# A change to a kernel

A Trainium2 kernel in raw Bass. Each change is traced through the code before it is run; then its result is given, and at the end why.

## The inputs

From the reference program:

~~~python
kernel_name = 'mk_gnn_resnorm_d1_gnn_r8_119b18'
_drawn_inputs = setup_inputs
def setup_inputs(seed: int=0):
    np.random.seed(seed)
    _w = jnp.asarray
    def _rec_inputs():
        import jax
        import jax.numpy as jnp
        _gk = jax.random.key(seed)
        x = -0.0003713 + 1 * jax.random.normal(jax.random.fold_in(_gk, 1), (12500, 128), jnp.float32)
        _s = jax.random.randint(jax.random.fold_in(_gk, 2), (100000,), 0, 12500, jnp.int32)
        _d = jax.random.randint(jax.random.fold_in(_gk, 3), (100000,), 0, 12500, jnp.int32)
        _loop = jnp.arange(12500, dtype=jnp.int32)
        src = jnp.concatenate([_s, _d, _loop])
        dst = jnp.concatenate([_d, _s, _loop])
        _o = jnp.argsort(dst, stable=True)
        src = src[_o]
        dst = dst[_o]
        edge_type_8 = jax.random.randint(jax.random.fold_in(_gk, 12), (212500,), 0, 8, jnp.int32)
        return (x, src, dst, edge_type_8)
    x, src, dst, edge_type_8 = _rec_inputs()
    def _L0_gnn_setup():
        import jax, jax.numpy as jnp
        import numpy as np
        N_NODES = 12500
        N_EDGES = 75000
        HID = 128
        N_ETYPES = 8
        key = jax.random.key(seed)
        ks = jax.random.split(key, 10)
        s = 1.0 / np.sqrt(HID)
        return {'h': jax.random.normal(ks[0], (N_NODES, HID), dtype=jnp.float32), 'edge_index': jax.random.randint(ks[1], (2, N_EDGES), 0, N_NODES, dtype=jnp.int64), 'edge_type': jax.random.randint(ks[2], (N_EDGES,), 0, N_ETYPES, dtype=jnp.int64), 'message_W': jax.random.uniform(ks[3], (N_ETYPES, HID, HID), jnp.float32, -s, s), 'message_b': jax.random.uniform(ks[4], (N_ETYPES, HID), jnp.float32, -s, s), 'gru_w_ih': jax.random.uniform(ks[5], (3 * HID, HID), jnp.float32, -s, s), 'gru_w_hh': jax.random.uniform(ks[6], (3 * HID, HID), jnp.float32, -s, s), 'gru_b_ih': jax.random.uniform(ks[7], (3 * HID,), jnp.float32, -s, s), 'gru_b_hh': jax.random.uniform(ks[8], (3 * HID,), jnp.float32, -s, s)}
    _L0_gnn_all = _L0_gnn_setup()
    _L0_gnn_in = {k: v for k, v in _L0_gnn_all.items() if k in ('message_W', 'message_b', 'gru_w_ih', 'gru_w_hh', 'gru_b_ih', 'gru_b_hh')}
    del _L0_gnn_all
    return {'x': x, 'src': src, 'dst': dst, 'edge_type_8': edge_type_8, 'L0_gnn_message_W': _L0_gnn_in['message_W'], 'L0_gnn_message_b': _L0_gnn_in['message_b'], 'L0_gnn_gru_w_ih': _L0_gnn_in['gru_w_ih'], 'L0_gnn_gru_w_hh': _L0_gnn_in['gru_w_hh'], 'L0_gnn_gru_b_ih': _L0_gnn_in['gru_b_ih'], 'L0_gnn_gru_b_hh': _L0_gnn_in['gru_b_hh']}
def setup_inputs(seed=0):
    import zlib
    import numpy as np
    out = dict(_drawn_inputs(seed))
    spreads = {}
    factors = {'L0_gnn_gru_b_ih': 4.308, 'L0_gnn_gru_b_hh': 5.666}
    for name, (base, spread) in spreads.items():
        noise = np.random.default_rng([zlib.crc32(name.encode()), seed]).standard_normal(out[name].shape)
        drawn = base * np.exp(spread * noise) if base else spread * noise
        out[name] = jnp.asarray(drawn.astype(out[name].dtype))
    for name, factor in factors.items():
        out[name] = (out[name] * factor).astype(out[name].dtype)
    return out
~~~

## The kernel

This version passes the check below. Parts that the changes do not touch are left out, as marked.

~~~python
from contextlib import ExitStack
import concourse.bass as bass
from concourse import mybir
P = 128
F32 = mybir.dt.float32
BF16 = mybir.dt.bfloat16
I32 = mybir.dt.int32
ALU = mybir.AluOpType
ACT = mybir.ActivationFunctionType
AX = mybir.AxisListType.X
EPS = 1e-5
NEWTON = 3
def gnn_kernel(nc, x, src, dst, etype, w_msg, b_msg, w_ih, w_hh, b_ih, b_hh, out):
    ds = bass.ds
    NODES, HID = x.shape
    EDGES = src.shape[0]
    TYPES = w_msg.shape[0]
# ... lines 18 to 20 left out
    SPAN = 16
    CODES = SPAN * TYPES
    WINDOW = 64
    LAG = 2
    EARLY = 10
# ... lines 26 to 71 left out
    APPLIED = 3 * WINDOW
    TURNED = APPLIED + HID
    acc = nc.dram_tensor("message_rows", (ACC_ROWS, HID), F32, kind="Internal").ap()
    ctx = ExitStack()
    with ctx:
# ... lines 77 to 89 left out
        sums_room = sb("sums_room", [P, TYPES * TURNED])
# ... lines 91 to 128 left out
        earlier = sb("earlier", [P, P])
        iota_i = sb("iota_i", [P, CODES], I32)
        iota_f = sb("iota_f", [P, CODES])
# ... lines 132 to 156 left out
        onehot = [sb(f"onehot{c}", [P, n, CODES]) for c, n in enumerate(EARLY_GROUPS)]
        counts = sb("counts", [P, 3, WINDOW])
        messages_T = sb("messages_T", [P, ACC_ROWS])
        loops = sb("loops", [2 * TYPES, P], BF16)
        def sets(name, cols, dt=F32):
            return [sb(f"{name}{s}", [P, cols], dt) for s in range(2)]
        x_next = sb("x_next", [P, HID])
        x_turned = sb("x_turned", [P, P])
        x_T = sb("x_T", [P, P])
        messages = sb("messages", [P, P])
        x_tile = sets("x_tile", HID)
        out_tile = sets("out_tile", HID)
        t_y = sets("t_y", HID)
        rz = sets("rz", 2 * HID)
        t_rh = sets("t_rh", HID)
        t_pre = sets("t_pre", HID)
        t_n = sets("t_n", HID)
        t_d = sets("t_d", HID)
        t_zd = sets("t_zd", HID)
        t_h = sets("t_h", HID)
        stats = sets("stats", nc.vector.BN_STATS_DIM)
        mean_var = sets("mean_var", nc.vector.BN_AGGR_DIM)
        var_eps = sets("var_eps", 1)
        half_bits = sets("half_bits", 1, I32)
        root_a = sets("root_a", 1)
        root_b = sets("root_b", 1)
        rstd = sets("rstd", 1)
        G_COLS = BLOCKS * P
        g_src_T, g_type_T, g_dst_T, g_raw_f = [work[:, n * G_COLS:(n + 1) * G_COLS].bitcast(F32) for n in range(4)]
        g_raw = work[:, 3 * G_COLS:4 * G_COLS].rearrange("p (b e) -> p b e", e=P)
        g_square = [onehot[0][:, k, :] for k in range(EARLY_GROUPS[0])]
        g_idx = sb("g_idx", [P, 1], I32)
        g_col = sb("g_col", [P, 1])
        g_wide = g_square[0]
        g_types = sb("g_types", [P, TYPES])
        g_rows = t_h[1]
        g_rows_T = g_square[1]
        g_same = g_square[2]
        g_before = g_square[3]
        g_n = sb("g_n", [P, 1])
        g_first = sb("g_first", [P, 1])
        g_rise = sb("g_rise", [P, 1])
        g_row = sb("g_row", [P, 1], I32)
        g_msg = g_square[4]
        g_sum = g_square[5]
        g_acc = t_zd[1]
        agg = [pb(f"agg{c}") for c in range(3)]
        cnt = pb("cnt")
        codes = pb("codes")
# ... lines 206 to 212 stand in the diff
        early_dst_in = sem("early_dst_in")
        early_type_in = sem("early_type_in")
        first_in = sem("first_in")
        dst_in = sem("dst_in")
        src_in = sem("src_in")
        type_in = sem("type_in")
        weights_in = sem("weights_in")
        consts = sem("consts")
        zeroed = sem("zeroed")
        prep = sem("prep")
        packing = sem("packing")
        src_f_ready = sem("src_f_ready")
        type_f_ready = sem("type_f_ready")
        src_turned = sem("src_turned")
        src_ready = sem("src_ready")
        rel_ready = sem("rel_ready")
        turned = sem("turned")
        turned_copied = sem("turned_copied")
        bias_steps = sem("bias_steps")
        bias_split = sem("bias_split")
        bias_in = sem("bias_in")
        banks_zero = sem("banks_zero")
        messages_zero = sem("messages_zero")
        offset_ready = sem("offset_ready")
        codes_ready = sem("codes_ready")
        early_ready = sem("early_ready")
        bad_ready = sem("bad_ready")
        bad_summed = sem("bad_summed")
        fits_ready = sem("fits_ready")
        next_ready = sem("next_ready")
        carried = sem("carried")
        words_ready = sem("words_ready")
        rel_words_ready = sem("rel_words_ready")
        fields_ready = sem("fields_ready")
        fields_turned = sem("fields_turned")
        fields_copied = sem("fields_copied")
        tiles_first_ready = sem("tiles_first_ready")
        tiles_first_in = sem("tiles_first_in")
        packed_code_ready = sem("packed_code_ready")
        packed_offset_ready = sem("packed_offset_ready")
        loops_zero = sem("loops_zero")
        spread_ready = sem("spread_ready")
        gathered = [sem(f"gathered{k}") for k in range(EARLY_ROUND)]
        gathered_second = [sem(f"gathered_second{k}") for k in range(EARLY_ROUND)]
        idx_ready = [sem(f"idx_ready{c}") for c in range(3)]
        masks_ready = [sem(f"masks_ready{c}") for c in range(3)]
# ... lines 259 to 264 left out
        counts_copied = sem("counts_copied")
        applied = sem("applied")
        window_added = [sem(f"window_added{c}") for c in range(2)]
        added = sem("added")
# ... lines 269 to 273 left out
        x_in = sem("x_in")
        x_tile_in = sem("x_tile_in")
        last_x_tile_in = sem("last_x_tile_in")
        xt_ready = sem("xt_ready")
        x_turned_ready = sem("x_turned_ready")
        x_T_ready = sem("x_T_ready")
        messages_ready = sem("messages_ready")
# ... lines 281 to 346 left out
        def since(r, first):
            return not isinstance(r, int) or r >= first
# ... lines 349 to 359 left out
        def wait_used(engine, semaphore, count):
            if not (isinstance(count, int) and count == 0):
                engine.wait_ge(semaphore, count)
        @block.sync
        def _(sp):
# ... lines 365 to 408 left out
            def load_x(j, n=P):
                wait_used(sp, xt_ready, j)
# ... lines 411 to 421 left out
            def round_(r):
                load_x(r)
                store_out(r - LAG - 1)
                load_x_tile(r - LAG)
            flag = load_flag(sp)
            with sp.If(flag):
# ... lines 428 to 437 left out
                for r in range(LAG + 1, EARLY - 1):
# ... lines 439 to 448 left out
                store_out(last - LAG - 1)
                load_x_tile(last - LAG)
                store_out(last - LAG)
# ... lines 452 to 485 left out
        def _(pool):
            nc.gpsimd.memset(ident[:], 0.0).then_inc(consts, 1)
            nc.gpsimd.memset(ones[:], 1.0).then_inc(consts, 1)
            nc.gpsimd.iota(iota_i[:], pattern=[[1, CODES]], base=0, channel_multiplier=0).then_inc(consts, 1)
            nc.gpsimd.iota(bound[:], pattern=[[P, EARLY]], base=-P * (LAG - 1), channel_multiplier=0).then_inc(consts, 1)
            nc.gpsimd.iota(row_bound[:], pattern=[[4 * P // ROUND, 3]], base=P * (EARLY - LAG + 1),
# ... lines 492 to 552 left out
        def _(act):
# ... lines 554 to 556 left out
            copy(src_f[:, 0, :], src_e[:, 0, :]).then_inc(src_f_ready, 1)
            act.wait_ge(src_turned, 1)
            copy(src_T[:, 0:EARLY_ROUND], turn[:, 0:EARLY_ROUND]).then_inc(src_ready, 1)
            copy(src_T[:, EARLY_ROUND:P], turn[:, EARLY_ROUND:P]).then_inc(src_ready, 1)
            with nc.allow_non_contiguous_dma(reason="the first dst of every early edge tile, once"):
                act.dma_start(first_early[0:1, :],
                              dst[0:EARLY_EDGES:P].rearrange("(p e) -> p e", p=1)).then_inc(first_in, 16)
            extra = EARLY_TILES - P
            act.wait_ge(early_src_in, 16)
            copy(src_f[0:extra, 1, :], src_e[0:extra, 1, :]).then_inc(src_f_ready, 1)
            act.wait_ge(src_turned, 2)
            copy(src_T[:, P:EARLY_TILES], agg[0][:, 0:extra]).then_inc(src_ready, 1)
            act.wait_ge(early_type_in, 32)
            copy(type_f[:, 0, :], type_e[:, 0, :])
            copy(type_f[0:extra, 1, :], type_e[0:extra, 1, :]).then_inc(type_f_ready, 1)
            act.wait_ge(turned, 1)
            copy(rel_T[:, 0:EARLY_TILES], agg[1][:, 0:EARLY_TILES]).then_inc(turned_copied, 1)
            act.wait_ge(turned, 2)
            copy(kinds_T[:, 0:EARLY_TILES, 0], agg[2][:, 0:EARLY_TILES]).then_inc(turned_copied, 1)
            act.wait_ge(zeroed, 1)
            for a in range(1, len(LOTS) - 1):
                n = (LOTS[a + 1] - LOTS[a]) // P
                copy(messages_T[:, LOTS[a]:LOTS[a + 1]].rearrange("p (n w) -> p n w", w=P),
                     zeros_f[:, 0:P].unsqueeze(1).broadcast_to([P, n, P])).then_inc(messages_zero, 1)
            act.wait_ge(turned, 3)
            copy(w_ih_T[:, :], gates[:, 0:GATE]).then_inc(turned_copied, 1)
            act.wait_ge(turned, 4)
            copy(w_hh_T[:, :], msg[:, 0:GATE]).then_inc(turned_copied, 1)
            def zero_sums(c):
                return copy(agg[c][:, :], zeros_f[:, :])
            def zero_counts():
                return copy(cnt[:, 0:3 * WINDOW], zeros_f[:, 0:3 * WINDOW])
            def next_indices(r, c, n, start):
                copy(idx[:, start:start + n], src_T[:, ds(column(r, start), n)]).then_inc(idx_ready[c], 1)
            def copy_sums(r, c):
                act.wait_ge(tiles_done[c], r + 1)
                wait_used(act, applied, r)
                read = copy(sums[:, :, c * WINDOW:(c + 1) * WINDOW], agg[c][:, :].rearrange("p (n t) -> p t n", t=TYPES))
                if isinstance(r, int) and r == LAST:
                    read.then_inc(sums_copied[c], 1)
                else:
                    read.then_inc(sums_read[c], 1)
                    act.wait_ge(sums_read[c], r + 1)
                    zero_sums(c).then_inc(sums_copied[c], 1)
            def copy_counts(r):
                act.wait_ge(counted, r + 1)
                wait_used(act, applied, r)
                if since(r, EARLY):
                    act.wait_ge(loops_added, r - (EARLY - 1))
                copy(counts[:, :, :], cnt[:, 0:3 * WINDOW].rearrange("p (c n) -> p c n", c=3)).then_inc(counts_read, 1)
                act.wait_ge(counts_read, r + 1)
                zero_counts().then_inc(counts_copied, 1)
            def copy_x_T(j):
                act.wait_ge(x_turned_ready, j + 1)
                wait_used(act, gates_ready, j)
                copy(x_T[:, :], x_turned[:, :]).then_inc(x_T_ready, 1)
            def copy_turned(j):
                act.wait_ge(xt_ready, j + 1)
                if since(j, 1):
                    act.wait_ge(x_T_ready, j)
                if since(j, EARLY):
                    act.wait_ge(loop_x_ready[1], j - (EARLY - 1))
                copy(x_turned[:, :], xt).then_inc(x_turned_ready, 1)
            def copy_loops(r):
                act.wait_ge(loops_added, r - (EARLY - 2))
                if since(r, EARLY + 1):
                    act.wait_ge(spread_done[1], r - EARLY)
                copy(loops[:, :], loops_T[:, ds((r - 1) * P, P)]).then_inc(loops_ready, 1)
            def copy_messages(j, nodes_added):
                act.wait_ge(*nodes_added)
                wait_used(act, gates_ready, j)
                copy(messages[:, :], messages_T[:, ds(j * P, P)]).then_inc(messages_ready, 1)
            def finish_rz(j):
                s = of(j)
                act.wait_ge(gates_ready, j + 1)
                if not s:
                    wait_used(act, zd_ready, j)
                nc.scalar.activation(rz[s][:, :], gates[:, 0:2 * HID], ACT.Sigmoid).then_inc(rz_ready, 1)
            def finish_n(j):
                s = of(j)
                act.wait_ge(pre_ready, j + 1)
                if not s:
                    wait_used(act, h_ready, j)
                nc.scalar.activation(t_n[s][:, :], t_pre[s][:, :], ACT.Tanh).then_inc(n_ready, 1)
            def fields_as_floats(r):
                for n, name in ((0, "src"), (2, "type"), (3, "next_kind")):
                    act.wait_ge(packing, AT[name])
                    copy(part(n).bitcast(F32)[:, 0:ROW_SLOTS], part(n)[:, 0:ROW_SLOTS]).then_inc(fields_ready, 1)
            def copy_field(n):
                field, chunk = divmod(n, CHUNKS)
                END = EARLY_TILES + PACKED_TILES
                act.wait_ge(fields_turned, n + 1)
                to = (src_T[:, EARLY_TILES:END], rel_T[:, EARLY_TILES:END],
                      kinds_T[:, EARLY_TILES:END, 0], kinds_T[:, EARLY_TILES:END, 1])[field]
# ... lines 651 to 659 stand in the diff
                    copy_sums(r, c)
                    if since(r, EARLY - 1):
# ... lines 662 to 679 stand in the diff
                finish_rz(r - LAG - 1)
                copy_counts(r)
                finish_n(r - LAG - 1)
                copy_turned(r - 1)
                copy_loops(r)
                copy_x_T(r - 1)
                finish_rz(r - LAG)
                finish_n(r - LAG)
                copy_sums(r, 0)
                finish_rz(r - 1)
                finish_n(r - 1)
            flag = load_flag(act)
            with act.If(flag):
                act.wait_ge(turned_copied, N_TURNED)
                for c in range(3):
                    zero_sums(c)
                zero_counts().then_inc(banks_zero, 1)
                each_round(act, round_)
                last_round()
            with act.Else():
                for n, (a, b0, nb) in enumerate(G_TURNS):
                    if b0 == 0:
                        act.wait_ge(g_raw_in, 48 * (a + 1))
                        copy(g_raw_f[:, :], work[:, 3 * G_COLS:4 * G_COLS]).then_inc(g_raw_f_ready, 1)
                    act.wait_ge(g_turned, n + 1)
                    copy((g_src_T, g_type_T, g_dst_T)[a][:, b0 * P:(b0 + nb) * P],
                         agg[n % 3][:, 0:nb * P]).then_inc(g_turned_copied, 1)
                with act.Fori(0, EDGE_TILES) as i:
                    act.wait_ge(g_xt_ready, i + 1)
                    copy(g_rows_T[:, :], agg[0][:, 0:P]).then_inc(g_xt_copied, 1)
                    act.wait_ge(g_sum_ready, i + 1)
                    copy(g_sum[:, :], msg[:, 0:HID]).then_inc(g_sum_copied, 1)
                with act.Fori(0, NODE_TILES) as j:
                    act.wait_ge(g_acc_turned, j + 1)
                    copy(messages_T[:, ds(j * P, P)], agg[0][:, 0:P]).then_inc(g_acc_copied, 1)
                def finish(j):
                    act.wait_ge(xt_ready, j + 1)
                    wait_used(act, gates_ready, j)
                    copy(x_T[:, :], xt).then_inc(x_T_ready, 1)
                    copy_messages(j, (g_acc_copied, NODE_TILES))
                    finish_rz(j)
                    finish_n(j)
                each_node_tile(act, finish)
        @block.vector
        def _(dve):
            steps = [0]
            def step(ins):
                steps[0] += 1
                ins.then_inc(prep, 1)
                dve.wait_ge(prep, steps[0])
            def pack(name, make, width=6 * PIECE, size=PIECE, one_by_one=False):
                base = AT[name] - 6
                for i in range(6):
# ... lines 733 to 825 left out
            nc.vector.tensor_copy(codes[:, 0:CODES], iota_f[:, :]).then_inc(codes_ready, 1)
# ... lines 827 to 831 left out
            step(nc.vector.tensor_reduce(bad_sum[0:1, 0:1], cnt[0:1, 0:N_BAD], AX, ALU.add))
# ... lines 833 to 850 left out
            def small_masks(r):
                wait_used(dve, counted, r)
                for c, n, start in groups(r):
                    cols = ds(column(r, start), n)
                    nc.vector.tensor_tensor(
                        node_mask[c][:, 0:n, :], rel_T[:, cols].unsqueeze(2).broadcast_to([P, n, SPAN]),
                        codes[:, 0:SPAN].unsqueeze(1).broadcast_to([P, n, SPAN]), ALU.is_equal)
                    nc.vector.tensor_tensor(
                        type_mask[c][:, 0:n, 0:2 * TYPES].rearrange("p n (a t) -> p n a t", t=TYPES),
                        kinds_T[:, cols, :].unsqueeze(3).broadcast_to([P, n, 2, TYPES]),
                        codes[:, 0:TYPES].unsqueeze(1).unsqueeze(1).broadcast_to([P, n, 2, TYPES]),
                        ALU.is_equal).then_inc(masks_ready[c], 1)
            def make_onehot(r, c):
                n, start = (EARLY_GROUPS[c], EARLY_START[c]) if early(r) else (GROUPS[c], START[c])
                wait_used(dve, tiles_done[c], r)
                nc.vector.tensor_tensor(
                    onehot[c][:, 0:n, :], code_T[:, ds(column(r, start), n)].unsqueeze(2).broadcast_to([P, n, CODES]),
                    codes[:, 0:CODES].unsqueeze(1).broadcast_to([P, n, CODES]),
                    ALU.is_equal).then_inc(onehot_ready[c], 1)
# ... lines 870 to 875 left out
            def add_messages(r, bank):
                nodes = first_nodes(r)
                dve.wait_ge(applied, r + 1)
                for c, node in enumerate(nodes):
                    ins = nc.vector.tensor_tensor(messages_T[:, ds(node, WINDOW)], messages_T[:, ds(node, WINDOW)],
                                                  bank[:, c * WINDOW:(c + 1) * WINDOW], ALU.add)
                    if c < len(nodes) - 1:
                        ins.then_inc(window_added[c], 1)
                        dve.wait_ge(window_added[c], r + 1)
                ins.then_inc(added, 1)
            def add_loops(r):
                nodes = first_nodes(r)
                dve.wait_ge(counts_copied, r + 1)
# ... lines 889 to 895 left out
            def loop_x(j, h):
                dve.wait_ge(x_turned_ready, j + 1)
                dve.wait_ge(spread_done[h], j - (EARLY - 2))
                dve.wait_ge(applied, j + 1)
                nc.vector.tensor_tensor(
                    sums[:, 4 * h:4 * h + 4, APPLIED:TURNED], turn[:, :].rearrange("p (t n) -> p t n", t=4),
                    x_turned[:, :].unsqueeze(1).broadcast_to([P, 4, P]), ALU.mult).then_inc(loop_x_ready[h], 1)
            def make_messages(j, due):
                dve.wait_ge(added, due)
                dve.wait_ge(applied, due)
                dve.wait_ge(gates_ready, j)
                nc.vector.tensor_tensor(messages[:, :], messages_T[:, ds(j * P, P)], msg[:, APPLIED:TURNED],
                                        ALU.add).then_inc(messages_ready, 1)
# ... lines 909 to 936 left out
            def finish_out(j):
                s = of(j)
                dve.wait_ge(n_ready, j + 1)
                if s:
                    dve.wait_ge(last_x_tile_in, 16)
                else:
                    dve.wait_ge(x_tile_in, (j + 1) * 16)
                nc.vector.tensor_tensor(t_d[s][:, :], x_tile[s][:, :], t_n[s][:, :], ALU.subtract).then_inc(d_ready, 1)
                dve.wait_ge(d_ready, j + 1)
                nc.vector.tensor_tensor(t_zd[s][:, :], t_d[s][:, :], rz[s][:, HID:2 * HID], ALU.mult).then_inc(zd_ready, 1)
                dve.wait_ge(zd_ready, j + 1)
                nc.vector.tensor_tensor(t_h[s][:, :], t_zd[s][:, :], t_n[s][:, :], ALU.add).then_inc(h_ready, 1)
                dve.wait_ge(h_ready, j + 1)
                nc.vector.tensor_tensor(t_y[s][:, :], t_h[s][:, :], x_tile[s][:, :], ALU.add).then_inc(y_ready, 1)
                dve.wait_ge(y_ready, j + 1)
                nc.vector.bn_stats(stats[s][:, :], t_y[s][:, :]).then_inc(stats_ready, 1)
                dve.wait_ge(fits_ready, 1)
                dve.wait_ge(stats_ready, j + 1)
                nc.vector.bn_aggr(mean_var[s][:, :], stats[s][:, :]).then_inc(mv_ready, 1)
                dve.wait_ge(mv_ready, j + 1)
                inverse_root(j)
                dve.wait_ge(root_steps, j * ROOT_STEPS + ROOT_STEPS)
                if not s:
                    wait_used(dve, out_stored, j * 16)
                nc.vector.tensor_scalar(out_tile[s][:, :], t_y[s][:, :], mean_var[s][:, 0:1], rstd[s][:, 0:1],
                                        ALU.subtract, ALU.mult).then_inc(out_ready, 1)
            def finish(j):
                finish_pre(j)
                finish_out(j)
# ... lines 966 to 998 left out
                pack_slots("next_kind", lambda i, a, b: nc.vector.tensor_scalar(
                    part(3)[:, a:b], word_row[:, a:b], SRC_BITS + TYPE_BITS, (1 << NEXT_BITS) - 1,
                    ALU.logical_shift_right, ALU.bitwise_and))
                pack_slots("shifts", lambda i, a, b: nc.vector.tensor_scalar(
                    shift_words[:, a:b], word_row[:, a:b], SHIFT, None, ALU.logical_shift_right))
            def take_nodes():
                pack_slots("rel", lambda i, a, b: nc.vector.tensor_tensor(
                    rel_words[:, a:b].rearrange("r (k e) -> r k e", e=P), shift_words[:, a:b].rearrange("r (k e) -> r k e", e=P),
                    shift_words[:, a:b:P].unsqueeze(2).broadcast_to([ROWS, (b - a) // P, P]), ALU.subtract))
                nc.vector.tensor_scalar(row_tiles_first[0:ROWS, :], shift_words[:, 0:ROW_SLOTS:P], row_first[0:ROWS, 0:1], None,
                                        ALU.add).then_inc(tiles_first_ready, 1)
                step(nc.vector.tensor_scalar(row_void[0:ROWS, :], iota_f[0:ROWS, 0:P], row_over[0:ROWS, 0:1], 1000.0,
                                             ALU.is_ge, ALU.mult))
                dve.wait_ge(packing, AT["rel"])
                over = rel_words[:, ROW_SLOTS - P:ROW_SLOTS]
                nc.vector.tensor_tensor(over, over, row_void[0:ROWS, :], ALU.add).then_inc(rel_words_ready, 1)
            def number_packed():
                dve.wait_ge(fields_copied, FIELDS * CHUNKS)
                for a in range(EARLY_TILES, TILES, 2 * P):
                    cols = slice(a, min(a + 2 * P, TILES))
                    last = nc.vector.scalar_tensor_tensor(out=code_T[:, cols], in0=rel_T[:, cols], scalar=float(TYPES),
                                                          in1=kinds_T[:, cols, 0], op0=ALU.mult, op1=ALU.add)
                last.then_inc(packed_code_ready, 1)
                dve.wait_ge(tiles_first_in, 16)
                first = first_packed[0:1, :].rearrange("p (i k) -> p i k", k=ROUND)
                off = offset_packed[0:1, :].rearrange("p (i k) -> p i k", k=ROUND)
                for a, n in zip(START, GROUPS):
                    last = nc.vector.tensor_tensor(off[:, :, a:a + n], first[:, :, a:a + n],
                                                   first[:, :, a:a + 1].broadcast_to([1, PACKED_COLS // ROUND, n]), ALU.subtract)
                last.then_inc(packed_offset_ready, 1)
                dve.wait_ge(packed_code_ready, 1)
            def prepare(r):
                if r == 1:
                    dve.wait_ge(type_in, ROW_DMAS * 16)
                    take_shifts()
                elif r == 2:
                    make_words()
                elif 3 <= r <= 5:
                    move_words(2 * r - 6)
                    move_words(2 * r - 5)
                elif r == 6:
                    move_words(6)
                    take_src()
                elif r == 7:
                    take_fields()
                    take_nodes()
                elif r == EARLY - 1:
# ... lines 1046 to 1069 stand in the diff
                if not since(r, EARLY):
                    prepare(r)
                small_masks(r + 1)
                make_onehot(r + 1, 0)
            def last_round():
                r = LAST
                finish_pre(r - LAG - 1)
                add_loops(r)
                add_messages(r - 1, msg)
                make_messages(r - LAG, r)
                loop_x(r - 1, 0)
                loop_x(r - 1, 1)
                finish_out(r - LAG - 1)
                finish_pre(r - LAG)
                finish_out(r - LAG)
                add_messages(r, agg[1])
                make_messages(r - 1, r + 1)
                finish_pre(r - 1)
                finish_out(r - 1)
            flag = load_flag(dve)
            with dve.If(flag):
                dve.wait_ge(turned_copied, 2)
                nc.vector.scalar_tensor_tensor(out=code_T[:, 0:EARLY_TILES], in0=rel_T[:, 0:EARLY_TILES], scalar=float(TYPES),
                                               in1=kinds_T[:, 0:EARLY_TILES, 0], op0=ALU.mult, op1=ALU.add).then_inc(early_ready, 1)
                dve.wait_ge(codes_ready, 1)
                small_masks(0)
                dve.wait_ge(early_ready, 1)
                make_onehot(0, 0)
                zero_first_lot()
                dve.wait_ge(messages_zero, N_MESSAGES_ZERO)
                each_round(dve, round_)
                last_round()
            with dve.Else():
                zero_first_lot()
                dve.wait_ge(type_in, ROW_DMAS * 16)
                for a, value in enumerate((0, 0, PAD_ROW)):
                    if a > 0:
                        dve.wait_ge(g_turned_copied, a * (len(G_TURNS) // 3))
                    nc.vector.memset(g_raw[:, BLOCKS - 1, :], value).then_inc(g_pad, 1)
                for k in range(TYPES):
                    dve.wait_ge(gathered_second[k], 16)
                nc.vector.memset(b_wide[:, :], 0.0).then_inc(g_bias_zero, 1)
                split_bias()
                dve.wait_ge(codes_ready, 1)
                dve.wait_ge(g_turned_copied, len(G_TURNS))
                STEPS = 6 + TYPES
                with dve.Fori(0, EDGE_TILES) as i:
# ... lines 1117 to 1137 left out
                    for t in range(1, TYPES):
                        bank = agg[2] if t < 4 else cnt
# ... lines 1140 to 1150 left out
        def _(pe):
# ... lines 1152 to 1165 left out
            nc.tensor.matmul(cnt[:, 0:N_BAD], ones[:, :], bad[:, :], start=True, stop=True).then_inc(bad_summed, 1)
            pe.wait_ge(weights_in, N_WEIGHTS * 16)
            for bank, w in ((gates, w_ih_rows), (msg, w_hh_rows)):
                for a in range(3):
                    last = nc.tensor.transpose(bank[:, a * P:(a + 1) * P], w[:, a, :], ident[:, :])
                last.then_inc(turned, 1)
            pe.wait_ge(turned_copied, N_TURNED)
            pe.wait_ge(zeroed, N_ZEROED)
            pe.wait_ge(offset_ready, 1)
            def offsets(r):
                if isinstance(r, int) and r == EARLY:
                    pe.wait_ge(packed_offset_ready, 1)
                offs = []
                for c, n, start in groups(r):
                    values = offset_early if early(r) else offset_packed
                    a = column(r, start) if early(r) else packed(r, start)
                    _, group = nc.values_load_multi_w_load_instructions(
                        values[0:1, ds(a, n)], engines=[pe.engine], min_val=0, max_val=WINDOW - SPAN,
                        skip_runtime_bounds_check_because="checked on the chip before this path is taken")
                    offs.append(group)
                return offs
            def count_tiles(r, offs):
                if isinstance(r, int) and r == 0:
                    pe.wait_ge(banks_zero, 1)
                else:
                    pe.wait_ge(counts_copied, r)
                for c, n, start in groups(r):
                    pe.wait_ge(masks_ready[c], r + 1)
                    for k in range(n):
                        last = nc.tensor.matmul(cnt[:, ds(offs[c][k] + c * WINDOW, SPAN)], type_mask[c][:, k, :],
                                                node_mask[c][:, k, :], start=False, stop=True, skip_group_check=True)
                last.then_inc(counted, 1)
            def sum_tiles(r, c, offs):
                _, n, start = groups(r)[c]
                if not (isinstance(r, int) and r == 0):
                    pe.wait_ge(sums_copied[c], r)
                pe.wait_ge(onehot_ready[c], r + 1)
                second = isinstance(r, int) and r == 1
                for k in range(n):
                    if second:
                        pe.wait_ge(gathered_second[start + k], 16)
                    elif not since(r, 1):
                        pe.wait_ge(gathered[start + k], 16)
                    else:
                        pe.wait_ge(gathered[start + k], r * 16)
                    last = nc.tensor.matmul(agg[c][:, ds(offs[c][k] * TYPES, CODES)],
                                            (rows_second if second else rows)[:, start + k, :],
                                            onehot[c][:, k, :], start=False, stop=True, skip_group_check=True)
                last.then_inc(tiles_done[c], 1)
# ... lines 1215 to 1221 stand in the diff
                loops_too = since(r, EARLY)
                pe.wait_ge(sums_copied[2], r + 1)
                pe.wait_ge(counts_copied, r + 1)
                wait_used(pe, added, r)
                if loops_too:
                    wait_loops(r)
                cols = TURNED if loops_too else APPLIED
                for t in range(TYPES):
                    nc.tensor.matmul(msg[:, 0:cols], w_type[:, t, :], sums[:, t, 0:cols], start=t == 0, stop=False,
                                     skip_group_check=True)
                nc.tensor.matmul(msg[:, 0:APPLIED], b_type[:, :], counts[:, :, :].rearrange("p c n -> p (c n)"),
                                 start=False, stop=True, skip_group_check=True).then_inc(applied, 1)
# ... lines 1234 to 1242 stand in the diff
                if h == 1:
                    pe.wait_ge(loop_x_ready[0], r - (EARLY - 1))
                elif isinstance(r, int) and r == EARLY:
                    pe.wait_ge(spread_ready, 1)
                    pe.wait_ge(fields_copied, FIELDS * CHUNKS)
                else:
                    pe.wait_ge(loop_x_ready[1], r - EARLY)
                for t in range(4):
                    last = nc.tensor.matmul(turn[:, t * P:(t + 1) * P], spread[:, 4 * h + t, :], loops[:, :], start=True, stop=True)
                last.then_inc(spread_done[h], 1)
            def gates_from_x(j):
                wait_used(pe, pre_ready, j)
                if isinstance(j, int) and j == 0:
                    pe.wait_ge(bias_in, PARTS * 16)
                pe.wait_ge(x_T_ready, j + 1)
                nc.tensor.matmul(gates[:, :], rows012[:, :], bias_parts[:, :], start=True, stop=False)
                nc.tensor.matmul(gates[:, 0:2 * HID], x_T[:, :], w_hh_T[:, 0:2 * HID], start=False, stop=False)
                nc.tensor.matmul(gates[:, 3 * HID:4 * HID], x_T[:, :], w_hh_T[:, 2 * HID:GATE], start=False, stop=False)
            def gates_from_messages(j):
                pe.wait_ge(messages_ready, j + 1)
                nc.tensor.matmul(gates[:, 0:GATE], messages[:, :], w_ih_T[:, :], start=False, stop=True).then_inc(gates_ready, 1)
            def make_gates(j):
                gates_from_x(j)
                gates_from_messages(j)
            def turn_field(n):
                field, chunk = divmod(n, CHUNKS)
                if field == 1:
                    pe.wait_ge(rel_words_ready, 1)
                else:
                    pe.wait_ge(fields_ready, (1, 0, 2, 3)[field])
                wait_used(pe, fields_copied, n)
                words = (src_words, rel_words, type_words, next_words)[field]
                for k in range(4):
                    a = (4 * chunk + k) * P
                    last = nc.tensor.transpose(turn[:, k * ROWS:(k + 1) * ROWS], words[:, a:a + P], ident[0:ROWS, 0:ROWS])
                last.then_inc(fields_turned, 1)
            def round_(r):
                offs = offsets(r)
# ... lines 1281 to 1292 stand in the diff
                    make_gates(r - LAG)
            def last_round():
                r = LAST
                offs = offsets(r)
                apply_weights(r - 1)
                count_tiles(r, offs)
                turn_x(r - 1)
                spread_loops(r, 0)
                spread_loops(r, 1)
                make_gates(r - LAG)
                wait_loops(r)
                for t in range(TYPES):
                    nc.tensor.matmul(msg[:, APPLIED:TURNED], w_type[:, t, :], sums[:, t, APPLIED:TURNED],
                                     start=t == 0, stop=t == TYPES - 1)
                sum_tiles(r, 0, offs)
                gates_from_x(r - 1)
                pe.wait_ge(counts_copied, r + 1)
                pe.wait_ge(sums_copied[0], r + 1)
                pe.wait_ge(sums_copied[1], r)
                nc.tensor.matmul(agg[1][:, 0:WINDOW], b_type[:, :], counts[:, 0, :], start=True, stop=False)
                for t in range(TYPES):
                    last = nc.tensor.matmul(agg[1][:, 0:WINDOW], w_type[:, t, :], sums[:, t, 0:WINDOW],
                                            start=False, stop=t == TYPES - 1)
                last.then_inc(applied, 1)
                gates_from_messages(r - 1)
            flag = load_flag(pe)
            with pe.If(flag):
                each_round(pe, round_)
                last_round()
            with pe.Else():
                for n, (a, b0, nb) in enumerate(G_TURNS):
                    if b0 == 0:
                        pe.wait_ge(g_raw_f_ready, a + 1)
                    if n >= 3:
                        pe.wait_ge(g_turned_copied, n - 2)
                    for b in range(nb):
                        last = nc.tensor.transpose(agg[n % 3][:, b * P:(b + 1) * P],
                                                   g_raw_f[:, (b0 + b) * P:(b0 + b + 1) * P], ident[:, :])
                    last.then_inc(g_turned, 1)
                pe.wait_ge(g_turned_copied, len(G_TURNS))
                pe.wait_ge(g_bias_in, 16)
                with pe.Fori(0, EDGE_TILES) as i:
                    pe.wait_ge(g_wide_ready, i + 1)
                    nc.tensor.transpose(agg[1][:, 0:P], g_wide[:, :], ident[:, :])
                    pe.wait_ge(g_gathered, (i + 1) * 16)
                    nc.tensor.transpose(agg[0][:, 0:P], g_rows[:, :], ident[:, :]).then_inc(g_xt_ready, 1)
                    pe.wait_ge(g_xt_copied, i + 1)
                    for h, bank in enumerate((agg[2], cnt)):
                        cols = slice(h * 4 * HID, (h + 1) * 4 * HID)
                        nc.tensor.matmul(bank[:, :], row0[:, :], b_wide[:, cols], start=True, stop=False)
                        last = nc.tensor.matmul(bank[:, :], g_rows_T[:, :],
                                                w_type[:, 4 * h:4 * h + 4, :].rearrange("p t d -> p (t d)"),
                                                start=False, stop=True)
                    last.then_inc(g_prod_ready, 1)
                    pe.wait_ge(g_msg_ready, i + 1)
                    nc.tensor.matmul(msg[:, 0:HID], g_same[:, :], g_msg[:, :], start=True, stop=True).then_inc(g_sum_ready, 1)
                def turn_acc(j):
# ... lines 1350 to 1354 left out
                def finish(j):
                    pe.wait_ge(x_in, (j + 1) * 16)
                    wait_used(pe, x_T_ready, j)
                    nc.tensor.transpose(xt, x_next[:, :], ident[:, :]).then_inc(xt_ready, 1)
# ... lines 1359 to 1377 left out
~~~

## The check

Each version is built for the chip and then run in the instruction-level simulator with its race detector on. The run must end, and the outputs must be finite and agree with the reference within bounds. A version can fail by a data race, a semaphore race, a deadlock, NaN or inf, wrong values, a read of memory that it has not written, or a refusal by the build. The simulator fills memory that was never written with NaN and refuses most reads of bytes that still belong to an earlier tile. The race detector takes semaphore waits and drains, with what follows from them, as order. Queue order serves between TensorE's matmuls and transposes, except in the row-tile case below; on another engine it does not order a compute instruction's write after an earlier compute instruction's read, whatever the distance. It also counts as data races, when nothing orders them, two engines on one PSUM bank and 32-partition quadrant, reads included; two matmuls from different row tiles of one tiling mode into one bank and quadrant; and two Pool instructions in which different Q7 cores both read or both write the same 16 partitions, the cores being counted from each operand's start partition. A wait on an engine's compute instruction covers its earlier compute instructions. Most reads of SBUF or PSUM bytes last written under another tensor's name are refused, padding included.

## Change 1, to the kernel above

~~~diff
--- before.py
+++ after.py
@@ -206,7 +206,7 @@
         msg = pb("msg")
         gates = pb("gates")
         turn = pb("turn")
-        xt = msg[:, TURNED:TURNED + P]
+        xt = codes[:, CODES:CODES + P]
         filled = sem("filled")
         src0_in = sem("src0_in")
         early_src_in = sem("early_src_in")
@@ -651,9 +651,15 @@
                 copy(to.rearrange("p (r k) -> p k r", k=ROW_TILES)[:, 4 * chunk:4 * chunk + 4, :],
                      turn[:, 0:4 * ROWS].rearrange("p (k r) -> p k r", k=4)).then_inc(fields_copied, 1)
             def round_(r):
+                if since(r, LAG + 1):
+                    finish_rz(r - LAG - 1)
                 if since(r, LAG):
                     copy_x_T(r - LAG)
+                if since(r, LAG + 1):
+                    finish_n(r - LAG - 1)
                 copy_counts(r)
+                if since(r, 1):
+                    copy_turned(r - 1)
                 if isinstance(r, int) and r == EARLY - 2:
                     fields_as_floats(r)
                 for c, _, _ in groups(r):
@@ -662,18 +668,10 @@
                         next_indices(r + 1, c, GROUPS[c], START[c])
                     for n in FIELD_STEPS.get((r, c), ()) if isinstance(r, int) else ():
                         copy_field(n)
-                    if c == 0:
-                        if since(r, LAG + 1):
-                            finish_rz(r - LAG - 1)
-                        if since(r, 1):
-                            copy_turned(r - 1)
-                        if since(r, EARLY):
-                            copy_loops(r)
-                    if c == 1:
-                        if since(r, LAG + 1):
-                            finish_n(r - LAG - 1)
-                        if since(r, LAG) and not since(r, EARLY + 1):
-                            copy_messages(r - LAG, (added, r))
+                    if c == 0 and since(r, EARLY):
+                        copy_loops(r)
+                    if c == 1 and since(r, LAG) and not since(r, EARLY + 1):
+                        copy_messages(r - LAG, (added, r))
             def last_round():
                 r = LAST
                 copy_x_T(r - LAG)
@@ -1046,24 +1044,22 @@
                     number_packed()
             def round_(r):
                 make_onehot(r, 1)
+                make_onehot(r, 2)
                 if since(r, LAG + 1):
                     finish_pre(r - LAG - 1)
-                make_onehot(r, 2)
+                    finish_out(r - LAG - 1)
+                if since(r, 1):
+                    add_messages(r - 1, msg)
                 if isinstance(r, int) and r == EARLY - 1:
                     dve.wait_ge(fields_turned, FIELDS * CHUNKS)
                     nc.vector.memset(loops_T[:, :], 0.0).then_inc(loops_zero, 1)
                     dve.wait_ge(loops_zero, 1)
                 if since(r, EARLY - 1):
                     add_loops(r)
-                if since(r, 1):
-                    add_messages(r - 1, msg)
                 if since(r, EARLY + 1):
                     make_messages(r - LAG, r)
                 if since(r, EARLY):
                     loop_x(r - 1, 0)
-                if since(r, LAG + 1):
-                    finish_out(r - LAG - 1)
-                if since(r, EARLY):
                     loop_x(r - 1, 1)
                 if isinstance(r, int) and r == 1:
                     split_bias()
@@ -1215,7 +1211,6 @@
             def wait_loops(r):
                 for h in range(2):
                     pe.wait_ge(loop_x_ready[h], r - (EARLY - 1))
-                pe.wait_ge(x_turned_ready, r)
                 if since(r, EARLY + 1):
                     pe.wait_ge(messages_ready, r - 1)
             def apply_weights(r):
@@ -1234,9 +1229,6 @@
             def turn_x(j):
                 pe.wait_ge(x_in, (j + 1) * 16)
                 wait_used(pe, x_turned_ready, j)
-                pe.wait_ge(added, j + 1)
-                if since(j, EARLY):
-                    pe.wait_ge(messages_ready, j)
                 nc.tensor.transpose(xt, x_next[:, :], ident[:, :]).then_inc(xt_ready, 1)
             def spread_loops(r, h):
                 pe.wait_ge(loops_ready, r - (EARLY - 1))
@@ -1281,12 +1273,12 @@
                 if since(r, 1):
                     apply_weights(r - 1)
                 count_tiles(r, offs)
+                if since(r, 1):
+                    turn_x(r - 1)
                 for c in range(3):
                     sum_tiles(r, c, offs)
                     for n in FIELD_STEPS.get((r, c), ()) if isinstance(r, int) else ():
                         turn_field(n)
-                    if c == 0 and since(r, 1):
-                        turn_x(r - 1)
                     if c < 2 and since(r, EARLY):
                         spread_loops(r, c)
                 if since(r, LAG):
~~~

### Trace

1. Hunks in order.
- `xt` moves from `msg[:, TURNED:TURNED + P]` (columns 320 to 447) to `codes[:, CODES:CODES + P]` (columns 128 to 255): PSUM banks `msg` and `codes`.
- ACT `round_`: `finish_rz`, `finish_n` and `copy_turned` move ahead of the `copy_sums` loop. Buffers are `rz`, `t_n`, `x_turned`; semaphores are `gates_ready`, `pre_ready`, `xt_ready`.
- ACT loop: `copy_loops` and `copy_messages` keep their places under flattened conditions.
- DVE `round_`: `make_onehot(r, 2)`, `finish_out` and `add_messages` come earlier; the two `loop_x` calls become adjacent.
- PE `wait_loops` loses `x_turned_ready >= r`.
- PE `turn_x` loses `added >= j + 1` and `messages_ready >= j`.
- PE `round_`: `turn_x(r - 1)` moves from after `sum_tiles(r, 0)` to before the loop.

2. Space and legality of the new `xt`. SPAN is 16. TYPES is 8 from `N_ETYPES`, so CODES is 128 and `xt` ends at column 256, or 1024 bytes. The body of `pb` is left out, but `agg`, `cnt`, `msg`, `gates` and `turn` are used up to 512 columns or nearly so, and there are eight names for eight banks. A transpose into fp32 PSUM from fp32 `x_next` is the same instruction as before. Columns 0 to 127 keep their data, because a transpose clears `has_written` bits and not bytes. The code values survive.

3. Who else uses bank `codes`? DVE writes it once with `nc.vector.tensor_copy(codes[:, 0:CODES], iota_f[:, :])`, and afterwards reads it in every round. `small_masks` reads `codes[:, 0:SPAN]` and `codes[:, 0:TYPES]`, and `make_onehot` reads `codes[:, 0:CODES]` on all 128 partitions. In the printed lines of the version before the change, only DVE touches this bank. Now PE writes it in `turn_x` and ACT reads it in `copy(x_turned[:, :], xt)`. The columns are disjoint from DVE's, but the Trainium skill's PSUM page makes the collision unit the bank and 32-partition quadrant, with reads against reads included. The question is whether semaphores keep the three engines apart.

4. First trip, r = 1, PE side. `apply_weights(0)` waits for `sums_copied[2] >= 1` and `counts_copied >= 1`. `count_tiles(1)` waits for `counts_copied >= 1` and for `masks_ready[c] >= 2` on c = 0, 1, 2. Then `turn_x(0)` waits for `x_in >= 16`; the `x_turned_ready` wait is skipped at j = 0. It then writes `codes[:, 128:256]`.
DVE side. `masks_ready[c]` reaches 2 in `small_masks(1)`, at the end of DVE round 0. What follows on DVE is `make_onehot(1, 0)`, then in round 1 `make_onehot(1, 1)` and `make_onehot(1, 2)`. Each reads `codes[:, 0:CODES]`.

5. Is `make_onehot(1, c)` ordered before `turn_x(0)`? That would need PE to wait first on `onehot_ready[c] >= 2`, or on something that follows that instruction on DVE. The `onehot_ready` wait is `pe.wait_ge(onehot_ready[c], r + 1)` in `sum_tiles(1, c)`, which PE now issues after `turn_x(0)`. `masks_ready` covers `small_masks(1)` and earlier DVE work only. Not ordered in this direction.
Is it ordered after? `make_onehot(1, c)` waits on `tiles_done[c] >= 1`, which comes from `sum_tiles(0, c)` in PE round 0, before `turn_x(0)`. DVE does not wait on `xt_ready` in any printed line. Not ordered in this direction either. The PE write and the DVE reads of one bank and quadrants are therefore concurrent.

6. ACT against DVE, same trip. `copy_turned(0)` waits for `xt_ready >= 1`, then reads the bank. DVE's `make_onehot(1, 1)` and `make_onehot(1, 2)` carry no wait that follows it, and ACT waits on no `onehot_ready` before this read; its `counted` wait in `copy_counts(1)` leads back to `masks_ready` only. This is a second unordered pair, read against read, which the check counts.

7. Middle trip, r = 5. `turn_x(4)` waits for `x_in >= 80` and `x_turned_ready >= 4`, after `masks_ready[c] >= 6`. DVE `make_onehot(5, 0)` needs `tiles_done[0] >= 5`, from PE round 4. The shape is the same, and nothing closes it. At `last_round`, `turn_x(LAST - 1)` follows `count_tiles(LAST)`, which waits on the masks of LAST. `sum_tiles(LAST, 0)` with its `onehot_ready[0]` wait again comes later, so `make_onehot(LAST, 0)` is open against it.

8. The dropped waits. `added >= j + 1` kept the old `xt` in `msg` away from DVE's `add_messages` reads of `msg`; `messages_ready >= j` did the same for `make_messages`. With `xt` out of `msg` those pairs disappear. `x_turned_ready` in `wait_loops` guarded ACT's read of `xt` before `apply_weights` wrote `msg`; it too has lost its object. What the waits protected against in `msg` has no replacement for `codes`.

9. Does the new order stall? In ACT round r, `finish_n(r-3)` needs `pre_ready >= r-2`, from DVE `finish_pre(r-3)`. DVE reaches that after `make_onehot(r, 2)`, whose `tiles_done[2] >= r` comes from PE round r-1. `copy_turned(r-1)` needs `xt_ready >= r`, and PE supplies it before waiting on any sum of round r. It also needs `x_T_ready >= r-1`, given by `copy_x_T(r-2)` earlier in the same round.
DVE `finish_out(r-3)` needs `n_ready >= r-2`, given before `copy_counts(r)`. `add_messages(r-1)` needs `applied >= r`, and `apply_weights(r-1)` needs `added >= r-1`, from the previous round. No cycle appears.

10. Rounds from 10 on. `loop_x(r-1, 0)` needs `spread_done[0] >= r-9`. PE's `spread_loops(r, 0)` needs `loops_ready`, which ACT gives in `copy_loops(r)` after `add_loops(r)`, already issued on DVE. `loop_x(r-1, 1)` needs `spread_done[1]`, which follows `loop_x_ready[0]`. This chain closes. `copy_turned(10)` in round 11 waits for `loop_x_ready[1] >= 1`, given in DVE round 10, so `x_turned` is not overwritten early.

11. Weighing. The certain fault is the sharing of bank `codes` by PE writes, ACT reads and DVE reads with no semaphore that orders DVE's `make_onehot` reads against the other two, open from round 1 and in every later round. Column disjointness does not help, since bank and quadrant decide. Deadlock, space and values look sound. The forecast is a data race reported on the `codes` bank, first between `turn_x(0)` or `copy_turned(0)` and a `make_onehot(1, c)`.

Verdict before the run: it fails with a data race (chance of passing: 4 in 100).

### Result

The version failed with a data race.

~~~text
PsumBankConflict: PSUM bank conflict (core 0): PE WRITE(codes) and the earlier DVE READ(codes) both use PSUM bank 4, partitions 0-31, and nothing orders them: the earlier instruction is DVE instruction #115 and engine PE is only synchronized with DVE instructions through #112.
Prior Instruction I-1811 : DVE TensorTensor wait:S[tiles_done2]>=1 out=[dt.float32@onehot2_set:[[640, 128], [1, 640]]] in=[dt.float32@code_T_set+29:[[1594, 128], [1, 5], [0, 128]], dt.float32@codes_set:[[512, 128], [0, 5], [1, 128]]] op=AluOpType.is_equal  update:S[onehot_ready2]++1
Current Instruction I-4168 :  PE Matmult wait:S[x_in]>=16 out=[dt.float32@codes_set+128:[[512, 128], [1, 128]]] in=[dt.float32@ident_set:[[128, 128], [1, 128]], dt.float32@x_next_set:[[128, 128], [1, 128]]] start_tensor_calc=True stop_tensor_calc=True is_transpose=True tile_size=(128, 128) tile_position=(0, 0)  update:S[xt_ready]++1
~~~

## Trying a fix

Step 5 found it: I-4168 is `turn_x(0)` on PE; I-1811, DVE #115, is `make_onehot(1, 2)`, beyond PE's knowledge through #112. `small_masks` shares the slip. Reading identical values from SBUF `iota_f` removes these bank reads and keeps the early `turn_x`, unlike restored waits.

~~~diff
--- before.py
+++ after.py
@@ -853,9 +853,9 @@
                     nc.vector.tensor_tensor(
                         node_mask[c][:, 0:n, :], rel_T[:, cols].unsqueeze(2).broadcast_to([P, n, SPAN]),
-                        codes[:, 0:SPAN].unsqueeze(1).broadcast_to([P, n, SPAN]), ALU.is_equal)
+                        iota_f[:, 0:SPAN].unsqueeze(1).broadcast_to([P, n, SPAN]), ALU.is_equal)
                     nc.vector.tensor_tensor(
                         type_mask[c][:, 0:n, 0:2 * TYPES].rearrange("p n (a t) -> p n a t", t=TYPES),
                         kinds_T[:, cols, :].unsqueeze(3).broadcast_to([P, n, 2, TYPES]),
-                        codes[:, 0:TYPES].unsqueeze(1).unsqueeze(1).broadcast_to([P, n, 2, TYPES]),
+                        iota_f[:, 0:TYPES].unsqueeze(1).unsqueeze(1).broadcast_to([P, n, 2, TYPES]),
                         ALU.is_equal).then_inc(masks_ready[c], 1)
             def make_onehot(r, c):
@@ -864,5 +864,5 @@
                 nc.vector.tensor_tensor(
                     onehot[c][:, 0:n, :], code_T[:, ds(column(r, start), n)].unsqueeze(2).broadcast_to([P, n, CODES]),
-                    codes[:, 0:CODES].unsqueeze(1).broadcast_to([P, n, CODES]),
+                    iota_f[:, 0:CODES].unsqueeze(1).broadcast_to([P, n, CODES]),
                     ALU.is_equal).then_inc(onehot_ready[c], 1)
             def first_nodes(r):
~~~

After the initial copy, the printed fast path leaves bank `codes` to PE and ACT, ordered by `xt_ready` and `x_turned_ready`. The copy precedes `masks_ready`, which PE awaits before `turn_x(0)`. `iota_f` already exists, so no space is added, and its values equal those copied. The remaining risks are a left-out reader of `codes`, a later overwrite of `iota_f`, or a hidden fault in the reordered rounds. The printed waits show no such fault, so passing is likely. Chance of passing: 82 in 100.

The patched version passed the check.

The run confirms that taking the fast path's reads of `codes` to `iota_f` clears the race; it was not run on a chip. It cures the fault: no wait is added, and the early `turn_x` stays. The three replaced operands were not tried singly. What it gives up is PSUM placement: those DVE instructions now have two SBUF inputs. That no left-out line of the fast path reads `codes` is not shown by the print. The `Else` path also waits on `codes_ready` on DVE and uses `xt`; its DVE lines are partly left out, so whether it reads `codes` beside the new `xt` cannot be told from the print. No other printed place needs mending.

## Why change 1 failed

The rule is bank and 32-partition quadrant, reads included, from the check and the Trainium skill's PSUM page; disjoint columns do not help. Before the change `xt` lay in `msg`, where the `added` and `messages_ready` waits in `turn_x` kept PE's write away from DVE's reads, and in the printed lines `codes` had no reader but DVE. A chip would be harmed if the accesses overlap: the page measures `PSUM_COLLISION` and wrong reads. Not run on a chip.

The trace in hindsight. Steps 4 and 5 decided it, and the message confirms their pair. Step 6's second pair, ACT's `copy_turned(0)` against DVE's `make_onehot(1, c)`, follows from the printed waits, but the message names one pair only, PE against DVE; the patched version lacks both, since those DVE reads have left the bank.

Steps 9 and 10, no deadlock, and step 8, the dropped waits, agree with the passing run, which kept the new order and did not restore those waits. Step 2 rested on the unseen body of `pb`, and step 3 on printed lines alone.

To carry over. When a PSUM scratch region moves into another bank, list every other engine that touches any column of that bank in the same 32-partition quadrants and find what orders each against the new write and read; disjoint columns order nothing.
